# A change to a kernel

A Trainium2 kernel in raw Bass. Each change is traced through the code before it is run; then its result is given, and at the end why.

## The inputs

From the reference program:

~~~python
kernel_name = 'mk_decoder_postln_d4_seqx_r4_60b82e'
~~~

The reference program's inputs, by name, type and shape:

~~~text
x: float32 [8, 100, 256]
ctx_1024: float32 [8, 361, 256]
mask_SxS_bc0: bool [100, 100]
mask_Bx1xSxS2_ik0: int32 [8, 1, 100, 361]
L0_attn_Wq: float32 [256, 256]
L0_attn_Wk: float32 [256, 256]
L0_attn_Wv: float32 [256, 256]
L0_attn_Wo: float32 [256, 256]
L0_xattn_Wq: float32 [256, 256]
L0_xattn_bq: float32 [256]
L0_xattn_Wk: float32 [256, 256]
L0_xattn_bk: float32 [256]
L0_xattn_Wv: float32 [256, 256]
L0_xattn_bv: float32 [256]
L0_xattn_Wp: float32 [256, 256]
L0_xattn_bp: float32 [256]
L0_ffn_weight: float32 [256, 256]
L0_ffn_ln_gamma: float32 [256]
L0_ffn_ln_beta: float32 [256]
L1_attn_w_in: float32 [1024, 256]
L1_attn_w_conv: float32 [512, 1, 4]
L1_attn_w_xproj: float32 [96, 512]
L1_attn_w_dt: float32 [512, 64]
L1_attn_b_dt: float32 [512]
L1_attn_A_log: float32 [512, 16]
L1_attn_D: float32 [512]
L1_attn_w_out: float32 [256, 512]
L1_xattn_Wq: float32 [256, 1024]
L1_xattn_bq: float32 [1024]
L1_xattn_Wk: float32 [256, 1024]
L1_xattn_bk: float32 [1024]
L1_xattn_Wv: float32 [256, 1024]
L1_xattn_bv: float32 [1024]
L1_xattn_Wo: float32 [1024, 256]
L1_xattn_bo: float32 [256]
L1_ffn_wq: float32 [256, 256]
L1_ffn_wk: float32 [256, 256]
L1_ffn_wv: float32 [256, 256]
L1_ffn_wp: float32 [256, 256]
L1_ffn_wo: float32 [256, 256]
L1_ffn_ln1_g: float32 [256]
L1_ffn_ln1_b: float32 [256]
L1_ffn_ln2_g: float32 [256]
L1_ffn_ln2_b: float32 [256]
L1_ffn_sel_w: float32 [256, 32]
L1_ffn_keys: float32 [32, 256, 128]
L1_ffn_values: float32 [32, 128, 256]
L2_attn_norm_w: float32 [256]
L2_attn_Wq: float32 [256, 256]
L2_attn_Wk: float32 [256, 256]
L2_attn_Wv: float32 [256, 256]
L2_attn_Wbeta: float32 [8, 256]
L2_attn_bbeta: float32 [8]
L2_attn_Wig: float32 [8, 256]
L2_attn_big: float32 [8]
L2_attn_Wog: float32 [8, 256]
L2_attn_bog: float32 [8]
L2_attn_Wout: float32 [256, 256]
L2_attn_bout: float32 [256]
L2_xattn_Wq: float32 [256, 256]
L2_xattn_Wk: float32 [256, 256]
L2_xattn_Wv: float32 [256, 256]
L2_xattn_hist_W: float32 [256, 512]
L2_xattn_hist_b: float32 [512]
L2_xattn_hist_ln_g: float32 [512]
L2_xattn_hist_ln_b: float32 [512]
L2_xattn_ctx_W1: float32 [512, 128]
L2_xattn_ctx_b1: float32 [128]
L2_xattn_ctx_W2: float32 [128, 1]
L2_xattn_ctx_b2: float32 [1]
L2_xattn_kg_W1: float32 [512, 256]
L2_xattn_kg_b1: float32 [256]
L2_xattn_kg_ln_g: float32 [256]
L2_xattn_kg_ln_b: float32 [256]
L2_xattn_kg_W2: float32 [256, 144]
L2_xattn_kg_b2: float32 [144]
L2_xattn_proj_W: float32 [256, 256]
L2_xattn_proj_b: float32 [256]
L2_ffn_gate_w: float32 [15, 256]
L2_ffn_fc1_w: float32 [15, 512, 256]
L2_ffn_fc1_b: float32 [15, 512]
L2_ffn_geglu_mult: float32 [15, 256]
L2_ffn_fc2_w: float32 [15, 256, 256]
L2_ffn_fc2_b: float32 [15, 256]
L2_ffn_s_fc1_w: float32 [1024, 256]
L2_ffn_s_fc1_b: float32 [1024]
L2_ffn_s_geglu_mult: float32 [512]
L2_ffn_s_fc2_w: float32 [256, 512]
L2_ffn_s_fc2_b: float32 [256]
L3_attn_wqk: float32 [256, 256]
L3_attn_wov: float32 [256, 256]
L3_xattn_W_q: float32 [256, 256]
L3_xattn_W_k: float32 [256, 256]
L3_xattn_W_v: float32 [256, 256]
L3_xattn_W_o: float32 [256, 256]
L3_ffn_g_shared: float32 [256]
L3_ffn_W1_s: float32 [2, 256, 1024]
L3_ffn_b1_s: float32 [2, 1024]
L3_ffn_W2_s: float32 [2, 1024, 256]
L3_ffn_b2_s: float32 [2, 256]
L3_ffn_g_routed: float32 [256]
L3_ffn_W1_r: float32 [8, 256, 1024]
L3_ffn_b1_r: float32 [8, 1024]
L3_ffn_W2_r: float32 [8, 1024, 256]
L3_ffn_b2_r: float32 [8, 256]
L3_ffn_centroids: float32 [256, 8]
~~~

## The kernel

This version passes the check below. Parts that the changes do not touch are left out, as marked.

~~~python
from collections import namedtuple
from contextlib import ExitStack, contextmanager
import numpy as np
import concourse.bass as bass
import concourse.mybir as mybir
F32 = mybir.dt.float32
F32R = mybir.dt.float32r
I32 = mybir.dt.int32
U8 = mybir.dt.uint8
ALU = mybir.AluOpType
ACT = mybir.ActivationFunctionType
AX = mybir.AxisListType
B, S, D = 8, 100, 256
KEYS = 361
P = 128
KT = D // P
TOK = B * S
KROWS = 121
# ... lines 19 to 43 left out
NORM_SEMS = ["y_ready", "resid_ready", "stats_ready", "meanvar_ready", "vareps_ready", "rstd_ready",
             "xnew_ready", "xnew_turned", "x_stored", "affine_step"]
def norm_sum_vector(dve, st, s, y, x_b, bias, j=0):
# ... lines 47 to 54 left out
def norm_stats_vector(dve, st, s, j=0):
    dve.bn_stats(st.stats[:, j, :], st.resid[:, j, :]).then_inc(s.stats_ready, 1)
    dve.wait_ge(s.stats_ready, j + 1)
    dve.bn_aggr(st.meanvar[:, j, :], st.stats[:, j, :]).then_inc(s.meanvar_ready, 1)
def normalise_vector(dve, st, s, j=0, gain=None, shift=None):
    out = st.xnew[:, j, :]
    dve.wait_ge(s.rstd_ready, j + 1)
    step = dve.tensor_scalar(out, st.resid[:, j, :], st.meanvar[:, j, 0:1], st.rstd[:, j:j + 1], ALU.subtract, ALU.mult)
# ... lines 63 to 70 left out
def rstd_pool(pool, st, s, j=0, eps=1e-5):
    pool.wait_ge(s.meanvar_ready, j + 1)
    pool.tensor_scalar(st.vareps[:, j:j + 1], st.meanvar[:, j, 1:2], eps, None, ALU.add).then_inc(s.vareps_ready, 1)
    pool.wait_ge(s.vareps_ready, j + 1)
    pool.tensor_tensor(st.rstd[:, j:j + 1], st.vareps[:, j:j + 1], st.minus_half[0:S, 0:1], ALU.pow).then_inc(s.rstd_ready, 1)
def store_pool(pool, st, s, x_b, j=0):
    pool.wait_ge(s.xnew_ready, j + 1)
    pool.tensor_copy(x_b, st.xnew[:, j, :]).then_inc(s.x_stored, 1)
def turn_tensor(pe, st, s, bank, j=0):
    pe.wait_ge(s.xnew_ready, j + 1)
    for k in range(KT):
        last = pe.transpose(st.ps[:, bank, k * S:(k + 1) * S], st.xnew[:, j, k * P:(k + 1) * P], st.ident[0:S, 0:S])
    last.then_inc(s.xnew_turned, 1)
def store_scalar(act, st, s, bank, xt_b, j=0):
# ... lines 85 to 87 left out
    def sb(n, shape):
        return ctx.enter_context(nc.sbuf_tensor(f"{name}_{n}", shape, F32))
    wide = State()
    wide.ps, wide.ident, wide.minus_half, wide.xnew = st.ps, st.ident, st.minus_half, st.X
    wide.resid = sb("all_resid", [S, B, D])
# ... lines 93 to 102 left out
def attention(nc, st, name, heads, hd, cross, w, bias=None, plus_one=False, mask=None, mask_dram=None,
# ... lines 104 to 118 left out
    bias = bias or {}
# ... lines 120 to 126 left out
    t_bank = lambda n: s_banks + n % t_banks
# ... lines 128 to 145 left out
        for i, (kind, part) in enumerate(parts):
            table[-1 if j == 0 else (j - 1) * groups + i * (groups - 1) // len(parts)].append((kind, j, part))
    through = [x for n in sorted(table) for x in table[n] if x[0] not in ("o", "norm")]
    place = {x: c for c, x in enumerate(through)}
    side_bank = lambda x: 6 + place[x] % 2
    with ExitStack() as ctx:
        def sb(n, shape, dt=F32):
            return ctx.enter_context(nc.sbuf_tensor(f"{name}_{n}", shape, dt))
        norm = st if per_turn == TURN else all_batches(nc, ctx, st, f"{name}_heads")
# ... lines 155 to 157 left out
        q_pad = sb("q_pad", [P, 2, heads, S]) if hpt > 1 else None
        kT = sb("kT", [P, 2, nf, nk]) if not own else None
        nv = per_turn if width <= D else 2
        vals = sb("vals", [krows, nv, ktiles, width])
        probs = sb("probs", [S, n_probs, pg, nkp])
        probsT = sb("probsT", [krows, 2, pg * ktiles * S])
        nmax, rsum, rinv = sb("nmax", [S, per_turn, heads]), sb("rsum", [S, per_turn, heads]), sb("rinv", [S, per_turn, heads])
# ... lines 165 to 180 left out
            def _(pool):
                pool.memset(probs[:], 0.0).then_inc(s.buffers_cleared, 1)
                pool.memset(vals[:], 0.0).then_inc(s.buffers_cleared, 1)
                if conv:
                    pool.memset(sm[:], 0.0).then_inc(s.buffers_cleared, 1)
        sems = ["xcur_ready", "ctx_ready", "kern_ready", "side_ready", "side_copied0", "side_copied1", "q_rotated", "k_rotated", "rope_step",
                "q_spread", "scores_ready", "masked_ready", "max_ready", "exp_done", "probs_turned", "probsT_ready", "values_done",
                "rsum_ready", "rinv_ready", "o_ready", "mask_loaded", "mask_ready", "bd_loaded", "first_tap", "tap_done", "sm_ready",
                "pool_tap", "rows_dve", "summed", "x_summed", "bias_added"]
        with turns_of(nc, B // per_turn) as turn, stage_sems(nc, sems + NORM_SEMS) as s, nc.Block() as block:
# ... lines 191 to 215 left out
            def x_b(j):
                return st.X[:, batch(j), :]
# ... lines 218 to 406 left out
            def _(act):
                def copy_out(x):
# ... lines 409 to 416 left out
                    elif kind in ("k", "rk"):
# ... lines 418 to 420 left out
                        if "k" in bias:
                            step = act.activation(to, st.ps[:, bank, 0:nk], ACT.Identity, bias=bias["k"][:, part:part + 1])
                        else:
                            step = act.activation(to, st.ps[:, bank, 0:nk], ACT.Copy)
                    elif kind == "v":
                        t, col = part
                        rows = min(krows, nk - t * krows)
                        step = act.activation(vals[0:rows, j % nv, t, col:col + vw], st.ps[0:rows, bank, 0:vw], ACT.Copy)
                    elif kind == "turn_o":
                        n = min(4, nf - part)
                        step = act.activation(oT[:, j % 2, part:part + n, :], tiles(n), ACT.Copy)
                    elif kind == "turn_x":
                        step = act.activation(inner.turned[:, :, batch(j), :] if inner else st.XT[:, :, batch(j), :], tiles(KT), ACT.Copy)
# ... lines 434 to 445 left out
                def exponentials(n):
# ... lines 447 to 465 left out
            def _(dve):
                def copy_out(x):
                    kind, j, part = x
# ... lines 469 to 477 left out
                    elif kind == "v":
                        t, col = part
                        rows = min(krows, nk - t * krows)
                        dve.tensor_tensor(vals[0:rows, j % nv, t, col:col + vw], st.ps[0:rows, bank, 0:vw], bias["v"][0:rows, col:col + vw],
                                          ALU.add).then_inc(copied, 1)
                    else:
                        resid = norm.resid[:, j, :]
# ... lines 485 to 510 left out
                def maxima(n):
# ... lines 512 to 516 left out
                    rows = score_tile(n)
                    if masked:
# ... lines 519 to 533 left out
                        rows = s_sb[:, n % 2]
                    dve.tensor_reduce(nmax[:, j, g * pg:(g + 1) * pg], rows, AX.X, ALU.max, negate=True).then_inc(s.max_ready, 1)
                def outputs(j):
                    sums = rsum[:, j, :]
                    dve.wait_ge(s.exp_done, (j + 1) * heads)
                    if plus_one:
                        dve.tensor_scalar(sums, sums, 1.0, None, ALU.add).then_inc(s.rsum_ready, 1)
                        dve.wait_ge(s.rsum_ready, j + 1)
                    dve.reciprocal(rinv[:, j, :], sums).then_inc(s.rinv_ready, 1)
                    dve.wait_ge(s.rinv_ready, j + 1)
                    dve.wait_ge(s.values_done, (j + 1) * groups)
# ... lines 545 to 549 left out
                    last.then_inc(s.o_ready, 1)
                for n in sorted(table):
# ... lines 552 to 559 left out
                    if conv and 0 <= n - lag < steps:
                        maxima(n - lag)
                    for x in table[n]:
                        if x[0] == "o":
                            outputs(x[1])
                        elif x[0] == "norm":
# ... lines 566 to 571 stand in the diff
    wt = st.w["f2w"]
    with ExitStack() as ctx:
        def sb(n, shape, dt=F32):
            return ctx.enter_context(nc.sbuf_tensor(f"l0f_{n}", shape, dt))
# ... lines 576 to 582 left out
        with stage_sems(nc, ["ones_set", "wabs_ready", "wsum_ready", "beta_step", "stats_done", "mv_done",
# ... lines 584 to 595 left out
            def _(pe):
                pe.wait_ge(s.ones_set, 1)
                pe.wait_ge(s.wabs_ready, 1)
                pe.matmul(st.ps[:, 0, 0:1], ones[:], wabs[:], start=True, stop=True).then_inc(s.wsum_ready, 1)
            @block.vector
            def _(dve):
                dve.tensor_reduce(wabs[:], wt, AX.X, ALU.add, apply_absolute_value=True).then_inc(s.wabs_ready, 1)
# ... lines 603 to 641 left out
            def _(pool):
                for j in range(B):
                    rstd_pool(pool, wide, s, j)
# ... lines 645 to 658 left out
            def _(act):
                for j in range(B):
                    act.wait_ge(s.xq_turned, j + 1)
                    act.activation(xqT[:, j], st.ps[:, j, 0:KT * S].rearrange("p (k t) -> p k t", k=KT), ACT.Copy).then_inc(s.xqT_ready, 1)
                for j in range(B):
                    store_scalar(act, wide, s, j, st.XT[:, :, j, :], j)
# ... lines 665 to 673 left out
def l1_attn(nc, st, dram):
    DIN, NS, R, TAPS = 512, 16, 64, 4
    M = DIN // P
    HALF = TOK // 2
# ... lines 678 to 684 left out
    with ExitStack() as ctx:
        def sb(n, shape, dt=F32):
            return ctx.enter_context(nc.sbuf_tensor(f"l1a_{n}", shape, dt))
# ... lines 688 to 691 left out
        with ExitStack() as ctx2:
            def sb2(n, shape, dt=F32):
                return ctx2.enter_context(nc.sbuf_tensor(f"l1a_{n}", shape, dt))
# ... lines 695 to 701 left out
                def _(pool):
                    pool.memset(hpad[:], 0.0).then_inc(s.hpad_zero, 1)
                    pool.wait_ge(s.a_done, 1)
                    pool.tensor_scalar(st.w["m_alog"], st.w["m_alog"], -1.0, None, ALU.mult).then_inc(s.a_negative, 1)
# ... lines 706 to 790 left out
        with ExitStack() as ctx2:
            def sb2(n, shape):
                return ctx2.enter_context(nc.sbuf_tensor(f"l1a_{n}", shape, F32))
# ... lines 794 to 877 left out
            def _(pool):
                for j in range(B):
                    rstd_pool(pool, wide, s, j)
# ... lines 881 to 889 left out
            def _(act):
                for j in range(B):
                    store_scalar(act, wide, s, j, st.XT[:, :, j, :], j)
            @block.vector
            def _(dve):
                all_norms_vector(dve, wide, s, lambda j: norm_sum_vector(dve, wide, s, st.ps[0:S, j, 0:D], st.X[:, j, :], None, j))
GATE_SEMS = ["logits_ready", "score_ready", "score_step", "top_ready", "picked_ready", "left_ready", "gate_step",
             "gate_ready", "gate_turned", "gateT_stored", "first_loaded"]
class Gate:
    def __init__(self, nc, ctx, name, experts, top, ones_in_front, ones_behind, turns_per_gate=1):
        def sb(n, shape):
            return ctx.enter_context(nc.sbuf_tensor(f"{name}_{n}", shape, F32))
# ... lines 902 to 904 left out
        self.scores = sb("scores", [S, B, experts + self.marks])
# ... lines 906 to 952 left out
def experts(nc, st, name, kind, units, weights_in, gate, gate_row, inputs, b2):
    HALF = TOK // 2
# ... lines 955 to 962 left out
    with ExitStack() as ctx:
        def sb(n, shape, dt=F32):
            return ctx.enter_context(nc.sbuf_tensor(f"{name}_{n}", shape, dt))
# ... lines 966 to 974 left out
        sems = ["gates_stored", "weights_loaded0", "weights_loaded1", "gates_loaded0", "gates_loaded1", "w_cut", "w_split", "x_cut", "x_split",
                "h_ready", "gelu_done", "prod_done", "hg_gated", "hg_cut", "hg_ready", "y_done", "y_copied"]
# ... lines 977 to 984 left out
            def col(sl, i):
                return biases[sl][:, i:i + 1]
# ... lines 987 to 1148 left out
            def _(pool):
                for j in range(B):
                    rstd_pool(pool, wide, s, j)
# ... lines 1152 to 1160 left out
            def _(act):
                for j in range(B):
                    store_scalar(act, wide, s, j, st.XT[:, :, j, :], j)
            @block.vector
            def _(dve):
                all_norms_vector(dve, wide, s, lambda j: norm_sum_vector(dve, wide, s, st.ps[0:S, j, 0:D], st.X[:, j, :], None, j))
# ... lines 1167 to 1169 left out
        sb = lambda n, shape: ctx.enter_context(nc.sbuf_tensor(f"l2f_{n}", shape, F32))
        st.yT = sb("yT", [P, KT, TOK])
# ... lines 1172 to 1176 left out
            def _(sp):
                landing.sync_first(sp, s)
            @block.gpsimd
            def _(pool):
                gate.pool_marks(pool, s)
            @block.tensor
            def _(pe):
                gate.tensor_logits(pe, st, s, st.XT, st.w["f8gate"].rearrange("p (k e) -> p k e", k=KT))
                gate.tensor_turn(pe, st, s)
            @block.scalar
            def _(act):
                act.wait_ge(s.score_step, 2)
                act.activation(raw[:], raw[:], ACT.Exp).then_inc(s.exp_done, 1)
                gate.scalar_store(act, st, s)
# ... lines 1191 to 1219 left out
        sb = lambda n, shape: ctx.enter_context(nc.sbuf_tensor(f"l3f_{n}", shape, F32))
        st.yT = sb("yT", [P, KT, TOK])
# ... lines 1222 to 1226 left out
            def _(sp):
                landing.sync_first(sp, s)
            @block.gpsimd
            def _(pool):
                gate.pool_marks(pool, s)
            @block.tensor
            def _(pe):
                gate.tensor_logits(pe, st, s, st.XT, st.w["f11gate"].rearrange("p (k e) -> p k e", k=KT))
                gate.tensor_turn(pe, st, s)
            @block.scalar
            def _(act):
                act.wait_ge(s.logits_ready, 1)
                act.wait_ge(s.marks_set, 1)
                act.activation(gate.scores[:, :, 0:E], gate.logits(st), ACT.Sigmoid).then_inc(s.score_ready, 1)
                gate.scalar_store(act, st, s)
# ... lines 1242 to 1255 left out
                def _(pool):
                    for j in range(B):
                        pool.wait_ge(s.sq_ready, j + 1)
                        pool.tensor_scalar(ms[:, j:j + 1], ss[:, j:j + 1], 1.0 / D, EPS, ALU.mult, ALU.add).then_inc(s.ms_ready, 1)
                        pool.wait_ge(s.ms_ready, j + 1)
                        pool.tensor_tensor(rrms[:, j:j + 1], ms[:, j:j + 1], st.minus_half[0:S, :], ALU.pow).then_inc(s.rms_ready, 1)
                @block.tensor
                def _(pe):
                    for j in range(B):
                        pe.wait_ge(s.xn_ready, j + 1)
                        for k in range(KT):
                            last = pe.transpose(st.ps[:, j, k * S:(k + 1) * S], xn[:, j, k * P:(k + 1) * P], st.ident[0:S, 0:S])
                        last.then_inc(s.xn_turned, 1)
# ... lines 1269 to 1292 left out
    E, TOP, H = 32, 4, 16
# ... lines 1294 to 1300 left out
        sb = lambda n, shape: ctx.enter_context(nc.sbuf_tensor(f"l1f_{n}", shape, F32))
        st.yT = sb("yT", [P, KT, TOK])
# ... lines 1303 to 1318 left out
                        def _(pool):
                            for j in range(B):
                                rstd_pool(pool, wide, s, j)
# ... lines 1322 to 1375 left out
                    def _(dve):
                        for n in range(0, TURN * pairs, 2):
                            copy_bd(dve, n)
# ... lines 1379 to 1391 left out
                    def _(act):
                        for n in range(1, TURN * pairs, 2):
                            copy_bd(act, n)
# ... lines 1395 to 1415 left out
            def _(sp):
                landing.sync_first(sp, s)
            @block.gpsimd
            def _(pool):
                gate.pool_marks(pool, s)
            @block.tensor
            def _(pe):
                gate.tensor_logits(pe, st, s, x2T, st.w["f5sel"].rearrange("p (k e) -> p k e", k=KT))
                gate.tensor_turn(pe, st, s)
            @block.scalar
            def _(act):
                act.wait_ge(s.logits_ready, 1)
                act.wait_ge(s.marks_set, 1)
                act.activation(gate.scores[:, :, 0:E], gate.logits(st), ACT.Sigmoid).then_inc(s.score_ready, 1)
                gate.scalar_store(act, st, s)
            @block.vector
            def _(dve):
                out, scores, left = gate.vector_pick(dve, s)
                dve.tensor_tensor(out, scores, left, ALU.subtract).then_inc(s.gate_ready, 1)
# ... lines 1435 to 1437 left out
def l2_attn(nc, st, dram):
    H, HD, EPS = 8, 32, 1e-6
# ... lines 1440 to 1447 left out
    with ExitStack() as ctx:
        def sb(n, shape):
            return ctx.enter_context(nc.sbuf_tensor(f"l2a_{n}", shape, F32))
# ... lines 1451 to 1453 left out
        q_pad = sb("q_pad", [P, TURN, H, S])
# ... lines 1455 to 1460 left out
            def _(pool):
                pool.memset(beta_pad[:], 0.0).then_inc(s.first_zero, 1)
        sems = ["sq_ready", "ms_ready", "rms_ready", "h_ready", "h_turned", "hT_ready", "vg_ready", "qk_ready", "rqk_ready",
                "vg_done", "gates_done", "qk_done", "rope_step", "rotated", "q_spread", "beta_turned", "beta_done", "f_ready",
                "entries_ready", "decay_ready", "scores_ready", "weighed_ready", "heads_done", "o_ready", "o_turned", "oT_ready"]
# ... lines 1466 to 1606 left out
def l2_xattn(nc, st, dram):
    H, C, TAPS, NT, EPS = 16, 512, 9, 3, 1e-5
# ... lines 1609 to 1613 left out
    rows = [min(KROWS, KEYS - t * KROWS) for t in range(NT)]
    with ExitStack() as ctx:
        sb = lambda n, shape, dt=F32: ctx.enter_context(nc.sbuf_tensor(f"l2x_{n}", shape, dt))
        kern = sb("kern", [P, B, W2])
        keep, mask_add = sb("keep", [S, S]), sb("mask_add", [S, S])
        with ExitStack() as ctx2:
# ... lines 1620 to 1631 left out
                def _(sp):
                    sp.dma_start(hist_rows[:], dram["hist_rows"]).then_inc(s.hist_rows_loaded, 16)
                    sp.wait_ge(s.hist_rows_loaded, 16)
                @block.gpsimd
                def _(pool):
                    pool.memset(hmv[:], 1.0).then_inc(s.buffers_set, 1)
                    pool.memset(pcol[:], 0.0).then_inc(s.buffers_set, 1)
# ... lines 1639 to 1763 left out
            sems = ["k1_ready", "kp_step", "kvar_done", "krstd_done", "kp_normed", "kp_done", "kp_turned", "kpT_done", "k2_ready", "kern_step",
                    "kern_exp", "kern8_done", "spread_ready", "spread_act", "mask_loaded", "rows_loaded", "keep_done"]
            with stage_sems(nc, sems) as s, nc.Block() as block:
                @block.sync
                def _(sp):
                    sp.dma_start(net_rows[:], dram["kernel_net_rows"]).then_inc(s.rows_loaded, 16)
                    sp.dma_start(m_u8[:], dram["self_mask"]).then_inc(s.mask_loaded, 16)
                @block.gpsimd
                def _(pool):
                    pool.wait_ge(s.kp_step, 3)
                    pool.tensor_scalar(kvar[:], kmv[:, 1:2], EPS, None, ALU.add).then_inc(s.kvar_done, 1)
                    pool.wait_ge(s.kvar_done, 1)
                    pool.tensor_tensor(krstd[:], kvar[:], st.minus_half[0:B, :], ALU.pow).then_inc(s.krstd_done, 1)
# ... lines 1777 to 1805 left out
                def _(dve):
# ... lines 1807 to 1821 left out
                    dve.tensor_reduce(kmax[:], kern8[:], AX.X, ALU.max).then_inc(s.kern_step, 1)
                    dve.wait_ge(s.kern_step, 2)
                    dve.tensor_tensor(kern8[:], kern8[:], kmax[:].unsqueeze(2).to_broadcast([B, H, TAPS]), ALU.subtract).then_inc(s.kern_step, 1)
                    dve.wait_ge(s.kern_exp, 1)
                    dve.tensor_reduce(ksum[:], kern8[:], AX.X, ALU.add).then_inc(s.kern_step, 1)
                    dve.wait_ge(s.kern_step, 4)
                    dve.reciprocal(kmax[:], ksum[:]).then_inc(s.kern_step, 1)
                    dve.wait_ge(s.kern_step, 5)
                    dve.tensor_tensor(kern8[:], kern8[:], kmax[:].unsqueeze(2).to_broadcast([B, H, TAPS]), ALU.mult).then_inc(s.kern8_done, 1)
# ... lines 1831 to 1834 left out
        shift = [st.shift[0:S, r:r + S] for r in range(3)]
        conv = Convolution(kern=kern, shift=shift, keep=keep[:], mask=mask_add[:])
        attention(nc, st, "l2x_a", H, 16, False, weights(st, "a7"), bias={"o": st.w["a7bo"]}, conv=conv, per_turn=B)
def k_major(w):
    n_in, n_out = w.shape
    return w.reshape(n_in // P, P, n_out).transpose(1, 0, 2).reshape(P, -1)
def per_partition(v):
    return v.reshape(-1, P).T
def on_all(v):
    return np.broadcast_to(v.reshape(1, -1), (P, v.size))
def tables():
    out = {}
    out["ident"] = np.eye(P, dtype=np.float32)
    causal = np.triu(np.ones((S, S), bool), 1)
# ... lines 1849 to 1854 stand in the diff
    inv = 1.0 / (10000.0 ** (np.arange(0, 16, 2, dtype=np.float32) / np.float32(16)))
    freq = np.outer(np.arange(KEYS, dtype=np.float32), inv.astype(np.float32)).astype(np.float32)
    angle = np.concatenate([freq, freq], 1)[:, np.arange(P) % 16].T
    sign = np.where(np.arange(P) % 16 < 8, -1.0, 1.0).astype(np.float32)[:, None]
    return np.cos(angle).astype(np.float32), (np.sin(angle) * sign).astype(np.float32)
# ... lines 1860 to 1872 left out
def rows_on_partitions(*parts):
    rows = np.concatenate(parts)
# ... lines 1875 to 1877 left out
def expert_units(a):
    keys, values = a["L1_ffn_keys"], a["L1_ffn_values"]
# ... lines 1880 to 1883 left out
    sw, sb, sm = a["L2_ffn_s_fc1_w"], a["L2_ffn_s_fc1_b"], a["L2_ffn_s_geglu_mult"]
# ... lines 1885 to 1887 left out
    mult = np.concatenate([a["L2_ffn_geglu_mult"], np.stack([sm[:f], sm[f:]])])
# ... lines 1889 to 1897 left out
def pack_plan():
    T = lambda n: (lambda a: k_major(a[n].T))
    N = lambda n: (lambda a: k_major(a[n]))
    col = lambda n: (lambda a: per_partition(a[n]))
    row = lambda n: (lambda a: on_all(a[n]))
    plan = [[] for _ in range(12)]
# ... lines 1904 to 1912 stand in the diff
               ("m_dt", 512, lambda a: np.concatenate([a["L1_attn_w_dt"].T, np.zeros((64, 512), np.float32)])),
               ("m_bdt", 4, col("L1_attn_b_dt")),
               ("m_alog", 64, lambda a: a["L1_attn_A_log"].reshape(4, P, 16).transpose(1, 0, 2).reshape(P, 64)),
               ("m_d", 4, col("L1_attn_D")), ("m_out", 1024, T("L1_attn_w_out"))]
# ... lines 1917 to 1935 left out
               ("f8b2", 256, lambda a: rows_on_partitions(a["L2_ffn_fc2_b"], a["L2_ffn_s_fc2_b"][None]))]
    plan[11] = [("f11gate", 16, N("L3_ffn_centroids")), ("f11gs", 2, col("L3_ffn_g_shared")), ("f11gr", 2, col("L3_ffn_g_routed")),
                ("f11b2", 256, lambda a: rows_on_partitions(a["L3_ffn_b2_s"], a["L3_ffn_b2_r"]))]
    plan[9] = [("a9q", 512, N("L3_attn_wqk")), ("a9o", 512, N("L3_attn_wov"))]
    plan[10] = [("a10q", 512, T("L3_xattn_W_q")), ("a10k", 512, T("L3_xattn_W_k")),
# ... lines 1941 to 1947 stand in the diff
        "x_features": a["x"].reshape(B, S, KT, P).transpose(3, 2, 0, 1),
        "ctx_features": a["ctx_1024"].reshape(B, KEYS, KT, P).transpose(3, 0, 2, 1),
        "key_mask": a["mask_Bx1xSxS2_ik0"].reshape(B, S, KEYS),
        "self_mask": a["mask_SxS_bc0"],
# ... lines 1952 to 1962 left out
def program(nc, dram, out, stages):
    plan = pack_plan()
    st = State()
    with ExitStack() as ctx:
        def sb(n, shape, dt=F32):
            return ctx.enter_context(nc.sbuf_tensor(n, shape, dt))
        st.X = sb("X", [S, B, D])
        st.XT = sb("XT", [P, KT, B, S])
        st.ctxT = sb("ctxT", [P, B, KT, KEYS])
        st.ps = ctx.enter_context(nc.psum_tensor("ps", [P, 8, BANK], F32))
        st.resid, st.xnew = sb("resid", [S, TURN, D]), sb("xnew", [S, TURN, D])
        st.stats, st.meanvar = sb("stats", [S, TURN, 6]), sb("meanvar", [S, TURN, 2])
        st.vareps, st.rstd = sb("vareps", [S, TURN]), sb("rstd", [S, TURN])
# ... lines 1976 to 1982 stand in the diff
        region = [sb(f"weights{r}", [P, size[r]]) for r in range(2)]
        packs = {}
        for i in stages:
            at = 0
# ... lines 1987 to 1990 left out
        start_loaded = ctx.enter_context(nc.semaphore("start_loaded"))
        half_set = ctx.enter_context(nc.semaphore("half_set"))
        pack_loaded = {i: ctx.enter_context(nc.semaphore(f"pack{i}_loaded")) for i in packs}
        x_out = ctx.enter_context(nc.semaphore("x_out"))
        with nc.Block() as block:
            @block.sync
            def _(sp):
                sp.dma_start(st.X[:], dram["x_tokens"]).then_inc(start_loaded, 16)
                sp.dma_start(st.XT[:], dram["x_features"]).then_inc(start_loaded, 16)
                sp.dma_start(st.tables[:], dram["tables"]).then_inc(start_loaded, 16)
                sp.dma_start(packs[stages[0]], dram[f"pack{stages[0]}"]).then_inc(pack_loaded[stages[0]], 16)
                sp.dma_start(st.ctxT[:], dram["ctx_features"]).then_inc(start_loaded, 16)
                sp.wait_ge(start_loaded, 64)
            @block.gpsimd
            def _(pool):
                pool.memset(st.minus_half[:], -0.5).then_inc(half_set, 1)
# ... lines 2007 to 2009 left out
                def _(sp, n=n, i=i):
                    if n + 1 < len(stages):
                        nxt = stages[n + 1]
                        sp.dma_start(packs[nxt], dram[f"pack{nxt}"]).then_inc(pack_loaded[nxt], 16)
                    sp.wait_ge(pack_loaded[i], 16)
            STAGES[i](nc, st, dram)
        with nc.Block() as block:
            @block.sync
            def _(sp):
                sp.dma_start(out.rearrange("b t d -> t b d"), st.X[:]).then_inc(x_out, 16)
                sp.wait_ge(x_out, 16)
def weights(st, prefix):
    view = lambda n: st.w[prefix + n].rearrange("p (k n) -> p k n", k=KT) if prefix + n in st.w else None
    return Attention(q=view("q"), k=view("k"), v=view("v"), o=st.w[prefix + "o"].rearrange("p (m n) -> p m n", n=D))
# ... lines 2024 to 2031 stand in the diff
def l3_xattn(nc, st, dram):
    view = lambda n: st.w[n].rearrange("p (k n) -> p k n", k=KT)
    rope = Rotation(cos=st.w["a10cos"], sin=st.w["a10sin"], q=view("a10rq"), k=view("a10rk"))
    attention(nc, st, "l3x", 16, 16, True, weights(st, "a10"), mask_dram=dram["key_mask"], rope=rope, per_turn=B)
def scaled_query_bias(nc, st, prefix, scale):
    bq = st.w[prefix + "bq"]
    with stage_sems(nc, ["bias_scaled"]) as s, nc.Block() as block:
        @block.vector
        def _(dve):
            dve.tensor_scalar(bq, bq, scale, None, ALU.mult).then_inc(s.bias_scaled, 1)
# ... lines 2042 to 2056 left out
~~~

## The check

Each version is built for the chip and then run in the instruction-level simulator with its race detector on. The run must end, and the outputs must be finite and agree with the reference within bounds. A version can fail by a data race, a semaphore race, a deadlock, NaN or inf, wrong values, a read of memory that it has not written, or a refusal by the build. The simulator fills memory that was never written with NaN and refuses most reads of bytes that still belong to an earlier tile.

## Change 1, to the kernel above

~~~diff
--- before.py
+++ after.py
@@ -566,6 +566,320 @@
                             normalise_vector(dve, norm, s, x[1], *((inner.gain, inner.shift) if inner else ()))
                         elif copied_by(x) == "dve":
                             copy_out(x)
+QUADS = 4
+PER_QUAD = 4
+SLOT = 32
+def quad_attention(nc, st, name, w, bias=None, plus_one=False):
+    H, HD = 16, 16
+    quads = B * QUADS
+    T = 3
+    rows = [min(KROWS, KEYS - t * KROWS) for t in range(T)]
+    S_BANK, T_BANK, O_BANK, SIDE = 0, 4, 6, 7
+    HALF = B // 2
+    with ExitStack() as ctx:
+        def sb(n, shape, dt=F32):
+            return ctx.enter_context(nc.sbuf_tensor(f"{name}_{n}", shape, dt))
+        norm = all_batches(nc, ctx, st, f"{name}_heads")
+        q_pad = sb("q_pad", [P, 2, KT, B, S])
+        kT = sb("kT", [P, 2, KT, KEYS])
+        vals = sb("vals", [KROWS, 2, T, QUADS, PER_QUAD, SLOT])
+        probs = sb("probs", [S, 2, PER_QUAD, T * KROWS])
+        probsT = sb("probsT", [KROWS, 2, T, PER_QUAD * S])
+        nmax = sb("nmax", [S, 2, PER_QUAD])
+        o_raw, o_inv = sb("o_raw", [P, 2, QUADS * S]), sb("o_inv", [P, 2, QUADS * S])
+        o_norm = sb("o_norm", [P, 2, QUADS * S])
+        q_shift = sb("q_shift", [P, 2, KT])
+        sems = ["vals_set", "probs_set", "shift_set", "x_biased",
+                "q_ready", "q_copied", "k_ready", "k_copied", "v_ready", "v_copied",
+                "scores_ready", "max_ready", "exp_done", "turned", "t0_copied", "t1_copied", "t2_copied", "values_done",
+                "raw_copied", "sums_ready", "inv_ready", "o_ready", "y_added"]
+        with stage_sems(nc, sems + NORM_SEMS) as s, nc.Block() as block:
+            x_b = lambda j: st.X[:, j, :]
+            heads_bank = lambda r: st.ps[0:S, S_BANK + r, 0:KEYS]
+            pair_tile = lambda a: st.ps[0:S, S_BANK + 2 * a:S_BANK + 2 * a + 2, 0:KEYS]
+            t_bank = lambda n, t: T_BANK + (T * n + t) % 2
+            o_tile = st.ps[:, O_BANK, 0:QUADS * S]
+            side = st.ps[:, SIDE]
+            def front_bank(kind, j, part):
+                if j > 0:
+                    return SIDE
+                return {"q": 0, "k": 2, "v": 4}[kind] + part
+            items = {n: {1: [], 2: [], 3: []} for n in range(-1, quads + 8)}
+            for j in range(1, B):
+                n = (j - 1) * QUADS
+                items[n][1].append(("k", j, 0))
+                items[n][3].append(("k", j, 1))
+                items[n + 2][2].append(("v", j, 0))
+                items[n + 2][3].append(("v", j, 1))
+                items[n + 3][1].append(("v", j, 2))
+            for m in range(KT):
+                items[1 + m][1].append(("q", 1, m))
+            for j in range(B):
+                n = j * QUADS
+                items[n + 5][3].append(("sums", j, 0))
+                items[n + 6][1].append(("y", j, 0))
+                items[n + 8][2].append(("turn_x", j, 0))
+            side_order = [x for n in sorted(items) for c in (1, 2, 3) for x in items[n][c]]
+            before = dict(zip(side_order[1:], side_order[:-1]))
+            def wait_side(pe, x):
+                if x not in before:
+                    return
+                kind, j, part = before[x]
+                if kind == "q":
+                    pe.wait_ge(s.q_copied, 2 * (KT * j + part + 1))
+                elif kind == "k":
+                    pe.wait_ge(s.k_copied, KT * j + part + 1)
+                elif kind == "v":
+                    pe.wait_ge(s.v_copied, T * j + part + 1)
+                elif kind == "sums":
+                    pe.wait_ge(s.inv_ready, j + 1)
+                elif kind == "y":
+                    pe.wait_ge(s.y_added, j + 1)
+                else:
+                    pe.wait_ge(s.x_stored, j + 1)
+            @block.gpsimd
+            def _(pool):
+                pool.memset(probs[:], 0.0).then_inc(s.probs_set, 1)
+                pool.memset(vals[:], 1.0).then_inc(s.vals_set, 1)
+                for j in range(B):
+                    if bias:
+                        pool.tensor_tensor(norm.resid[:, j, :], x_b(j), bias["o"][0:S, :], ALU.add).then_inc(s.x_biased, 1)
+                for j in range(B):
+                    rstd_pool(pool, norm, s, j)
+            @block.tensor
+            def _(pe):
+                def project(x):
+                    kind, j, part = x
+                    bank = front_bank(kind, j, part)
+                    if kind == "q":
+                        for k in range(KT):
+                            last = pe.matmul(st.ps[:, bank, 0:HALF * S], w.q[:, k, part * P:(part + 1) * P], st.XT[:, k, j * HALF:(j + 1) * HALF, :],
+                                             start=(k == 0), stop=(k == KT - 1))
+                        last.then_inc(s.q_ready, 1)
+                    elif kind == "k":
+                        for k in range(KT):
+                            last = pe.matmul(st.ps[:, bank, 0:KEYS], w.k[:, k, part * P:(part + 1) * P], st.ctxT[:, j, k, :],
+                                             start=(k == 0), stop=(k == KT - 1))
+                        last.then_inc(s.k_ready, 1)
+                    else:
+                        for k in range(KT):
+                            last = pe.matmul(st.ps[0:rows[part], bank, 0:D], st.ctxT[:, j, k, part * KROWS:part * KROWS + rows[part]], w.v[:, k, :],
+                                             start=(k == 0), stop=(k == KT - 1))
+                        last.then_inc(s.v_ready, 1)
+                def on_the_side(x):
+                    kind, j, part = x
+                    wait_side(pe, x)
+                    if kind in ("q", "k", "v"):
+                        project(x)
+                    elif kind == "sums":
+                        pe.wait_ge(s.raw_copied, j + 1)
+                        pe.matmul(side[:, 0:QUADS * S], st.spread16, o_raw[:, j % 2, :], start=True, stop=True).then_inc(s.sums_ready, 1)
+                    elif kind == "y":
+                        pe.wait_ge(s.o_ready, j + 1)
+                        for u in range(QUADS):
+                            last = pe.matmul(side[0:S, 0:D], o_norm[:, j % 2, u * S:(u + 1) * S], w.o[:, u, :], start=(u == 0), stop=(u == QUADS - 1))
+                        last.then_inc(s.y_ready, 1)
+                    else:
+                        pe.wait_ge(s.xnew_ready, j + 1)
+                        for k in range(KT):
+                            last = pe.transpose(side[:, k * S:(k + 1) * S], st.X[:, j, k * P:(k + 1) * P], st.ident[0:S, 0:S])
+                        last.then_inc(s.xnew_turned, 1)
+                def scores(n, a):
+                    j, u = divmod(n, QUADS)
+                    m, par = divmod(u, 2)
+                    if u == 0 and a == 0:
+                        pe.wait_ge(s.q_copied, 2 * KT * (j // HALF + 1))
+                    if par == 0 and a == 0:
+                        pe.wait_ge(s.k_copied, KT * j + m + 1)
+                    if n > 0:
+                        pe.wait_ge(s.exp_done, 2 * (n - 1) + a + 1)
+                    for r in (2 * a, 2 * a + 1):
+                        group = slice(SLOT * r, SLOT * (r + 1))
+                        last = pe.matmul(heads_bank(r), q_pad[group, par, m, j, :], kT[group, j % 2, m, :], start=True, stop=True,
+                                         tile_position=(SLOT * r, 0))
+                    last.then_inc(s.scores_ready, 1)
+                def turn(n, t):
+                    if t == 0:
+                        pe.wait_ge(s.exp_done, 2 * n + 2)
+                        if n == 0:
+                            pe.wait_ge(s.v_copied, 2)
+                        else:
+                            pe.wait_ge(s.t1_copied, n)
+                    elif t == 1:
+                        if n > 0:
+                            pe.wait_ge(s.t2_copied, n)
+                    else:
+                        pe.wait_ge(s.t0_copied, n + 1)
+                    for r in range(PER_QUAD):
+                        last = pe.transpose(st.ps[0:KROWS, t_bank(n, t), r * S:(r + 1) * S], probs[:, n % 2, r, t * KROWS:(t + 1) * KROWS],
+                                            st.ident[0:S, 0:S])
+                    last.then_inc(s.turned, 1)
+                def values(n):
+                    j, u = divmod(n, QUADS)
+                    pe.wait_ge(s.t0_copied, n + 1)
+                    pe.wait_ge(s.t1_copied, n + 1)
+                    pe.wait_ge(s.t2_copied, n + 1)
+                    if u == 0:
+                        pe.wait_ge(s.v_copied, T * (j + 1))
+                        if j > 0:
+                            pe.wait_ge(s.raw_copied, j)
+                    for t in range(T):
+                        for r in range(PER_QUAD):
+                            last = pe.matmul(st.ps[SLOT * r:SLOT * (r + 1), O_BANK, u * S:(u + 1) * S], vals[:, j % 2, t, u, r, :],
+                                             probsT[:, n % 2, t, r * S:(r + 1) * S], start=(t == 0), stop=(t == T - 1),
+                                             tile_position=(0, SLOT * r))
+                    last.then_inc(s.values_done, 1)
+                for m in range(KT):
+                    project(("k", 0, m))
+                for m in range(KT):
+                    project(("q", 0, m))
+                for t in range(T):
+                    project(("v", 0, t))
+                for n in range(quads + 8):
+                    if n < quads:
+                        scores(n, 0)
+                    if 0 <= n - 2 < quads:
+                        values(n - 2)
+                    for x in items[n][1]:
+                        on_the_side(x)
+                    if n < quads:
+                        scores(n, 1)
+                    if 0 <= n - 1 < quads:
+                        turn(n - 1, 0)
+                        turn(n - 1, 1)
+                    for x in items[n][2]:
+                        on_the_side(x)
+                    if 0 <= n - 1 < quads:
+                        turn(n - 1, 2)
+                    for x in items[n][3]:
+                        on_the_side(x)
+            @block.scalar
+            def _(act):
+                def copy_out(x):
+                    kind, j, part = x
+                    if kind == "k":
+                        act.wait_ge(s.k_ready, KT * j + part + 1)
+                        ps = st.ps[:, front_bank(kind, j, part), 0:KEYS]
+                        if bias:
+                            step = act.activation(kT[:, j % 2, part, :], ps, ACT.Identity, bias=bias["k"][:, part:part + 1])
+                        else:
+                            step = act.activation(kT[:, j % 2, part, :], ps, ACT.Copy)
+                        step.then_inc(s.k_copied, 1)
+                    elif kind == "turn_x":
+                        act.wait_ge(s.xnew_turned, j + 1)
+                        act.activation(st.XT[:, :, j, :], side[:, 0:KT * S].rearrange("p (k t) -> p k t", k=KT), ACT.Copy).then_inc(s.x_stored, 1)
+                def exponentials(n, a):
+                    act.wait_ge(s.max_ready, 2 * n + a + 1)
+                    if a == 0 and n == 0:
+                        act.wait_ge(s.probs_set, 1)
+                    if a == 0 and n >= 2:
+                        act.wait_ge(s.turned, T * (n - 1))
+                    for r in (2 * a, 2 * a + 1):
+                        last = act.activation(probs[:, n % 2, r, 0:KEYS], heads_bank(r), ACT.Exp, bias=nmax[:, n % 2, r:r + 1])
+                    last.then_inc(s.exp_done, 1)
+                def copy_turned(n, t):
+                    act.wait_ge(s.turned, T * n + t + 1)
+                    if n >= 2:
+                        act.wait_ge(s.values_done, n - 1)
+                    act.activation(probsT[:, n % 2, t, :], st.ps[0:KROWS, t_bank(n, t), 0:PER_QUAD * S], ACT.Copy).then_inc((s.t1_copied, s.t2_copied)[t - 1], 1)
+                for m in range(KT):
+                    copy_out(("k", 0, m))
+                for n in range(quads + 8):
+                    if 0 <= n - 2 < quads:
+                        copy_turned(n - 2, 2)
+                    if n < quads:
+                        exponentials(n, 0)
+                    if n >= QUADS + 1 and (n - QUADS - 1) % QUADS == 0 and (n - QUADS - 1) // QUADS < B:
+                        j = (n - QUADS - 1) // QUADS
+                        act.wait_ge(s.values_done, QUADS * (j + 1))
+                        act.activation(o_raw[:, j % 2, :], o_tile, ACT.Identity, bias=st.plus16 if plus_one else 0.0).then_inc(s.raw_copied, 1)
+                    for x in items[n][1]:
+                        copy_out(x)
+                    if 0 <= n - 1 < quads:
+                        copy_turned(n - 1, 1)
+                    if n < quads:
+                        exponentials(n, 1)
+                    for c in (2, 3):
+                        for x in items[n][c]:
+                            copy_out(x)
+            @block.vector
+            def _(dve):
+                def copy_out(x):
+                    kind, j, part = x
+                    if kind == "q":
+                        dve.wait_ge(s.q_ready, KT * j + part + 1)
+                        ps = st.ps[:, front_bank(kind, j, part), 0:HALF * S].rearrange("p (b t) -> p b t", t=S)
+                        for par in range(2):
+                            out = q_pad[:, par, part, j * HALF:(j + 1) * HALF, :]
+                            if bias:
+                                step = dve.tensor_scalar(out, ps, st.quarter16[:, par:par + 1], q_shift[:, par, part:part + 1], ALU.mult, ALU.add)
+                            else:
+                                step = dve.tensor_scalar(out, ps, st.quarter16[:, par:par + 1], None, ALU.mult)
+                            step.then_inc(s.q_copied, 1)
+                    elif kind == "v":
+                        dve.wait_ge(s.v_ready, T * j + part + 1)
+                        if j == 0 and part == 0:
+                            dve.wait_ge(s.vals_set, 1)
+                        n = rows[part]
+                        out = vals[0:n, j % 2, part, :, :, 0:HD].rearrange("k u r d -> k (u r) d")
+                        ps = st.ps[0:n, front_bank(kind, j, part), 0:D].rearrange("k (h d) -> k h d", d=HD)
+                        if bias:
+                            step = dve.tensor_tensor(out, ps, bias["v"][0:n, :].rearrange("k (h d) -> k h d", d=HD), ALU.add)
+                        else:
+                            step = dve.tensor_copy(out, ps)
+                        step.then_inc(s.v_copied, 1)
+                    elif kind == "sums":
+                        dve.wait_ge(s.sums_ready, j + 1)
+                        dve.reciprocal(o_inv[:, j % 2, :], side[:, 0:QUADS * S]).then_inc(s.inv_ready, 1)
+                        dve.wait_ge(s.inv_ready, j + 1)
+                        dve.tensor_tensor(o_norm[:, j % 2, :], o_raw[:, j % 2, :], o_inv[:, j % 2, :], ALU.mult).then_inc(s.o_ready, 1)
+                    elif kind == "y":
+                        dve.wait_ge(s.y_ready, j + 1)
+                        if bias:
+                            dve.wait_ge(s.x_biased, j + 1)
+                        dve.tensor_tensor(norm.resid[:, j, :], side[0:S, 0:D], norm.resid[:, j, :] if bias else x_b(j), ALU.add).then_inc(s.y_added, 1)
+                        dve.wait_ge(s.y_added, j + 1)
+                        norm_stats_vector(dve, norm, s, j)
+                if bias:
+                    for par in range(2):
+                        dve.tensor_scalar(q_shift[:, par, :], bias["q"], st.quarter16[:, par:par + 1], None, ALU.mult).then_inc(s.shift_set, 1)
+                    dve.wait_ge(s.shift_set, 2)
+                for m in range(KT):
+                    copy_out(("q", 0, m))
+                for t in range(T):
+                    copy_out(("v", 0, t))
+                for n in range(quads + 8):
+                    if n < quads:
+                        maxima(dve, s, nmax, pair_tile, n, 0)
+                    for x in items[n][1]:
+                        copy_out(x)
+                    if n < quads:
+                        maxima(dve, s, nmax, pair_tile, n, 1)
+                    if 0 <= n - 1 < quads:
+                        dve.wait_ge(s.turned, T * (n - 1) + 1)
+                        if n - 1 >= 2:
+                            dve.wait_ge(s.values_done, n - 2)
+                        dve.tensor_copy(probsT[:, (n - 1) % 2, 0, :], st.ps[0:KROWS, t_bank(n - 1, 0), 0:PER_QUAD * S]).then_inc(s.t0_copied, 1)
+                    for c in (2, 3):
+                        for x in items[n][c]:
+                            copy_out(x)
+                    if n % QUADS == 3 and n >= QUADS + 3 and (n - QUADS - 3) // QUADS < B:
+                        normalise_vector(dve, norm, s, (n - QUADS - 3) // QUADS)
+def maxima(dve, s, nmax, pair_tile, n, a):
+    dve.wait_ge(s.scores_ready, 2 * n + a + 1)
+    if a == 0 and n >= 2:
+        dve.wait_ge(s.exp_done, 2 * (n - 1))
+    dve.tensor_reduce(nmax[:, n % 2, 2 * a:2 * a + 2], pair_tile(a), AX.X, ALU.max, negate=True).then_inc(s.max_ready, 1)
+def of_quads(w):
+    order = quad_heads()
+    return w.reshape(w.shape[0], 16, 16)[:, order].reshape(w.shape[0], -1)
+def quad_heads():
+    return [8 * m + 2 * r + par for m in range(KT) for par in range(2) for r in range(PER_QUAD)]
+def quad_rows(w):
+    out = np.zeros((PER_QUAD, SLOT, QUADS, D), w.dtype)
+    heads = w.reshape(16, 16, D)[quad_heads()].reshape(QUADS, PER_QUAD, 16, D)
+    out[:, :16] = heads.transpose(1, 2, 0, 3)
+    return out.reshape(P, QUADS * D)
 def l0_ffn(nc, st, dram):
     QB, EPS, LN_EPS = 128.0, 1e-5, 1e-3
     ROUND = 12582912.0
@@ -1849,6 +2163,10 @@
     out["shift"] = np.eye(P, S + 2, 1, dtype=np.float32)
     for hd in (16, 64):
         out[f"head_mask{hd}"] = (np.arange(P)[:, None] // hd == np.arange(P // hd)[None, :]).astype(np.float32)
+    slot = np.arange(P) % SLOT
+    out["quarter16"] = np.stack([np.where(slot // 16 == par, 0.25, 0.0) for par in range(2)], 1).astype(np.float32)
+    out["plus16"] = (slot >= 16).astype(np.float32)[:, None]
+    out["spread16"] = (np.arange(P)[:, None] == np.arange(P)[None, :] // SLOT * SLOT + 16).astype(np.float32)
     out["causal"] = np.concatenate([np.where(causal, MASKED, 0.0), np.zeros((P - S, S))]).astype(np.float32)
     return out
 def rope_of_16():
@@ -1904,9 +2222,9 @@
     plan[0] = [("a0q", 512, T("L0_attn_Wq")), ("a0k", 512, T("L0_attn_Wk")),
                ("a0v", 512, T("L0_attn_Wv")), ("a0o", 512, T("L0_attn_Wo"))]
     plan[1] = [("a1q", 512, T("L0_xattn_Wq")), ("a1k", 512, T("L0_xattn_Wk")),
-               ("a1v", 512, T("L0_xattn_Wv")), ("a1o", 512, T("L0_xattn_Wp")),
+               ("a1v", 512, lambda a: k_major(of_quads(a["L0_xattn_Wv"].T))), ("a1o", QUADS * D, lambda a: quad_rows(a["L0_xattn_Wp"].T)),
                ("a1bq", 2, col("L0_xattn_bq")),
-               ("a1bk", 2, col("L0_xattn_bk")), ("a1bv", 256, row("L0_xattn_bv")), ("a1bo", 256, row("L0_xattn_bp"))]
+               ("a1bk", 2, col("L0_xattn_bk")), ("a1bv", 256, lambda a: on_all(of_quads(a["L0_xattn_bv"][None]))), ("a1bo", 256, row("L0_xattn_bp"))]
     plan[2] = [("f2w", 512, N("L0_ffn_weight")), ("f2g", 256, row("L0_ffn_ln_gamma")), ("f2b", 256, row("L0_ffn_ln_beta"))]
     plan[3] = [("m_in", 2048, T("L1_attn_w_in")), ("m_conv", 16, lambda a: a["L1_attn_w_conv"].reshape(4, P, 4).transpose(1, 0, 2).reshape(P, 16)),
                ("m_xproj", 384, T("L1_attn_w_xproj")),
@@ -1941,7 +2259,8 @@
                 ("a10v", 512, T("L3_xattn_W_v")), ("a10o", 512, T("L3_xattn_W_o")),
                 ("a10cos", KEYS, lambda a: rope_of_16()[0]), ("a10sin", KEYS, lambda a: rope_of_16()[1]), ("a10rq", 512, lambda a: k_major(swap_halves(a["L3_xattn_W_q"].T, 16))), ("a10rk", 512, lambda a: k_major(swap_halves(a["L3_xattn_W_k"].T, 16)))]
     return plan
-TABLES = [("ident", P), ("causal", S), ("shift", S + 2), ("head_mask16", P // 16), ("head_mask64", P // 64)]
+TABLES = [("ident", P), ("causal", S), ("shift", S + 2), ("head_mask16", P // 16), ("head_mask64", P // 64),
+          ("quarter16", 2), ("plus16", 1), ("spread16", P)]
 def lay_out(a):
     out = {
         "x_tokens": a["x"].transpose(1, 0, 2),
@@ -1976,7 +2295,7 @@
         st.minus_half = sb("minus_half", [P, 1])
         st.tables = sb("tables_sb", [P, sum(n for _, n in TABLES)])
         ends = np.cumsum([n for _, n in TABLES])
-        st.ident, st.causal, st.shift, heads16, heads64 = (st.tables[:, int(end) - n:int(end)] for (_, n), end in zip(TABLES, ends))
+        st.ident, st.causal, st.shift, heads16, heads64, st.quarter16, st.plus16, st.spread16 = (st.tables[:, int(end) - n:int(end)] for (_, n), end in zip(TABLES, ends))
         st.head_mask = {16: heads16, 64: heads64}
         st.w = {}
         size = [max([sum(n for _, n, _ in plan[i]) for i in stages if i % 2 == r] + [1]) for r in range(2)]
@@ -2024,8 +2343,8 @@
 def l0_attn(nc, st, dram):
     attention(nc, st, "l0a", 16, 16, False, weights(st, "a0"), mask=st.causal[0:S, :], per_turn=B)
 def l0_xattn(nc, st, dram):
-    bias = scaled_query_bias(nc, st, "a1", 0.25)
-    attention(nc, st, "l0x", 16, 16, True, weights(st, "a1"), bias=bias, plus_one=True, per_turn=B)
+    bias = {n: st.w["a1b" + n] for n in "qkvo"}
+    quad_attention(nc, st, "l0x", weights(st, "a1"), bias=bias, plus_one=True)
 def l1_xattn(nc, st, dram):
     bias = scaled_query_bias(nc, st, "a4", 0.125)
     attention(nc, st, "l1x", 16, 64, True, weights(st, "a4"), bias=bias)
~~~

### Trace

1. Hunks in order.
   - Hunk 1 adds `quad_attention`, `maxima`, `of_quads`, `quad_heads` and `quad_rows`. PSUM use: banks 0-3 scores, 4-5 transposes, 6 outputs, 7 side.
   - Hunk 2 adds tables `quarter16`, `plus16`, `spread16`.
   - Hunk 3 repacks `a1v`, `a1o` (1024 wide) and `a1bv`.
   - Hunks 4 and 5 widen `TABLES` and unpack it.
   - Hunk 6 routes `l0_xattn` to the new function, with unscaled biases.

2. Head layout. q and k are not permuted. For part m, partition 32r+16par+d is head 8m+2r+par, which is what `quad_heads` lists for u=2m+par. `quarter16` zeroes the other half of each 32-slot, so a K=32 product over the group gives one head, scaled by 0.25. The bias is `q_shift` = bq*quarter16, also scaled. `of_quads` orders v columns as (u r) d, matching `"k u r d -> k (u r) d"`. `quad_rows` gives row 32r+d, column block u. These agree.

3. Values. `vals` is set to 1.0, and columns 16-31 stay 1. Output partitions 32r+16..31 hold the sum of probs, and `plus16` adds 1 there. The softmax gets +1 against exp(score-max), as in the old `plus_one`. `spread16` as lhsT selects row 32r+16 for each output partition of that slot, which is the sum. Padding: probs columns 361-362 stay 0 from the memset; the third tile has rows=119, and rows 119-120 of `vals` are 1 times probs 0, so finite. o_norm rows 16-31 are 1 and meet zero rows of `w.o`. `weights(st,"a1").o` rearranges 1024 columns to m=4. The values agree.

4. Shapes. `pair_tile` [100,2,361] reduced over X gives [100,2], with `nmax` slice [100,2]. ACT's Exp uses `nmax[:, n%2, r:r+1]`, [100,1]. q projection: 400 columns of fp32, within a bank. Transposes to [121, 400] within a bank. `o_raw` is [128,400]. The `spread16` matmul has K=128, M=128. `bias=... 0.0` is not used here because `plus_one` is True. `side[0:S,0:D]` accumulates over 4 u. `q_shift[:, par, :]` [P,2] from `bias["q"]` [P,2] with scalar [P,1]. Are all legal? `rinv`-like operands start at partition 0. The `quarter16[:, par:par+1]` pointer scalars are fp32. Score matmuls with `tile_position=(32r,0)`: operands start at partition 32r, K=32, M=100, output bank r. Each row tile has its own bank; the Trainium skill's PSUM page says that different row tiles are not able to access the same bank at the same time.

5. Column tiles in the value matmuls: lhsT is [121,32], output partitions 32r..32r+31, bank 6, `tile_position=(0,32r)`. Groups: for each u, t runs outside r. `start` at t=0 clears the bits of the bank on quadrant r only; the later t=1,2 set and add at columns u. Quadrants are independent, and the earlier u columns are complete, with data kept. K=121 spans all four row groups, so there is no row-tile conflict. Closed.

6. Order of `scores` and bank reuse. scores(n,a) waits exp_done ≥ 2(n-1)+a+1, i.e. Exp of (n-1,a), which follows its max_ready. Front: q uses banks 0,1; k banks 2,3; v banks 4,5,6. scores(0,0) waits q_copied ≥ 4 and k_copied ≥ 1. Is k part 1 in bank 3 copied before scores(0,1) writes banks 2,3? That step has only the exp_done wait when n>0. For n=0,a=1, k(0,0) in bank 2 was covered by k_copied≥1, but bank 3 (k part 1) is not covered by any wait on PE: before scores(0,1) stand scores(0,0) and items[0][1].

7. items[0][1] for j=1: n=0, so `items[0][1]` holds ("k",1,0), emitted after scores(0,0) and before scores(0,1). Its `wait_side`: is it first in side_order? items[-1] is empty and items[0][1] has one entry, so it is the first and has no wait. It writes bank 7 and `project` waits on nothing. So scores(0,1), r=3, writes bank 3 while ACT's copy of k(0,1) from bank 3 need not have ended on PE's view.

8. Could another chain order it? PE's waits before scores(0,1): q_copied ≥ 4 from DVE, whose waits are q_ready and shift_set; k_copied ≥ 1 from ACT's first copy. ACT's second copy, `copy_out(("k",0,1))`, is issued right after the first and increments k_copied to 2. The matmul of r=3 starts with no wait for 2. DVE does `q_copied` from q_ready 1 and 2, independent of ACT's second copy. So nothing orders ACT's read of bank 3, columns 0:361, against PE's write of `heads_bank(3)`, partitions 0-99, columns 0:361. The race detector would see a WAR across engines. Does r=2 or r=3 read kT part 1? No, m=0 there. So no dependency helps.

9. Is a count reading of line `KT * j + m + 1` different? With j=0,m=0 it is 1; u=0 → divmod(0,2)=(0,0). Confirmed as 1. At n=2 the wait becomes 2, too late. For v in banks 4-6: turn(0,0) waits v_copied ≥ 2, covering banks 4 and 5; bank 6 is covered by values(0) at 3. Those fronts are explicitly guarded, while bank 3 has none.

10. The other accesses, briefly. Is k(1,0) into kT slot 1 safe: first use. k(2,0) rewrites slot 0, part 0 by ACT at n=4, after exponentials(4,0), which follow scores(4,0), after all scores of j=0; closed by max_ready. q part copies for j≥4 are written at n=1,2 into other batches. vals slot 0 for j=2 is written by DVE at n=6 block 2, after waiting `values_done` ≥ n-2 = 4 for the t0 copy at n=6: values of quads 0-3 done; closed. probs slot reuse waits turned ≥ 3(n-1), so turn of n-2 is done.

11. Transposes: the bank rotation is (3n+t)%2: n=0 gives 4,5,4; n=1 gives 5,4,5. turn(1,0) on bank 5 follows t1_copied ≥ 1; turn(1,1) on bank 4 waits t2_copied ≥ 1; turn(1,2) on 5 waits t0_copied ≥ 2. Correct. ACT at iteration n copies t2 of n-2 first, while PE's turn(n-2,2) was at n-1; no cycle. O-bank: values(4) at PE n=6 waits raw_copied ≥ 1; ACT does it at n=5 after values_done ≥ 4, at PE n=5; no cycle.

12. Side: turn_x(0) at n=8 block 2 waits xnew_ready; DVE normalises at n=7 end, after rstd. In PE, items[9] etc. follow through `wait_side`. "y" copied waits y_added j+1, incremented once per j. XT is written at turn_x while q(1) projection of all tokens was already at n=1,2; PE q_ready precedes. Closed.

13. Forecast: the deciding place is the missing wait between ACT's copy of k(0,1) out of bank 3 and `scores(0, 1)` into bank 3. ACT's Identity copy of 361 columns runs directly after the first copy, whereas the PE must pass two score matmuls and four k-part matmuls, so timing may hide it; but a detector that judges by ordering would flag it regardless. This is a PSUM access pair that no semaphore orders, met at the first quad, ahead of anything else found.

Verdict before the run: it fails with a data race (chance of passing: 14 in 100).

### Result

The version failed with a data race.

~~~text
PsumBankConflict: PSUM bank conflict (core 0): PE WRITE(ps) and the earlier Activation READ(ps) both use PSUM bank 3, partitions 0-31, and nothing orders them: the earlier instruction is Activation instruction #178 and engine PE is only synchronized with Activation instructions through #177.
Prior Instruction I-3195 : ACT Activation wait:S[k_ready]>=2 out=[dt.float32@l0x_kT_set+361:[[1444, 128], [1, 361]]] in=[dt.float32@ps_set+1536:[[4096, 128], [1, 361]], dt.float32@weights1_set+2563:[[5155, 128], [1, 1]], 1, 0] func=ActivationFunctionType.Identity  update:S[k_copied]++1
Current Instruction I-1763 :  PE Matmult out=[dt.float32@ps_set+1536:[[4096, 100], [1, 361]]] in=[dt.float32@l0x_kT_set+138624:[[1444, 32], [1, 361]], dt.float32@l0x_q_pad_set+307200:[[3200, 32], [1, 100]]] start_tensor_calc=True stop_tensor_calc=True tile_size=(32, 128) tile_position=(96, 0)  update:S[scores_ready]++1
~~~

## Trying a fix

Steps 6 to 8 found this. Activation #178 is the second front copy, from bank 3 into `kT` offset 361; `scores(0, 1)` overwrites the bank at `tile_position=(96, 0)`, with PE synchronized only through #177. PE must wait for `k_copied` 2 there. A wait before the pair spares `scores(0, 0)`.

~~~diff
--- before.py
+++ after.py
@@ -692,4 +692,6 @@
                     if par == 0 and a == 0:
                         pe.wait_ge(s.k_copied, KT * j + m + 1)
+                    if n == 0 and a == 1:
+                        pe.wait_ge(s.k_copied, KT)
                     if n > 0:
                         pe.wait_ge(s.exp_done, 2 * (n - 1) + a + 1)
~~~

The second increment of `k_copied` belongs to the copy out of bank 3, so the new wait orders that read before the r=3 matmul. ACT issues both front copies before its loop and they need only `k_ready` 1 and 2, so no cycle arises. The other front banks have waits already, and later score tiles wait for `exp_done`. The remaining risk is a fault further on in the long new pipeline, or in its values, that this stop hid. Chance of passing: 85 in 100.

The patched version passed the check.

The run confirms that the wait orders bank 3's evacuation before its reuse, and that no second fault fails the check; the patched version was not run on a chip. The patch cures the fault and keeps the whole change. It gives up only the chance for `scores(0, 1)` to start before the second front copy ends; `scores(0, 0)` and all later quads keep their waits.

## Why change 1 failed

The deciding rule is in the message and on the Trainium skill's PSUM page: a PE write and an ACT read of one bank and quadrant need an order. Before the change `l0_xattn` called `attention`, whose PE lines are left out, so what ordered its banks is not shown. On a chip (not run) an overlap would raise `PSUM_COLLISION` and could corrupt the copied keys; timing might hide it, but no line of the failing version prevents it.

The trace in hindsight. Steps 6 to 9 decided it: they found the wait value 1, bank 3 uncovered, and no other chain from ACT's second copy to PE. The result confirms that finding.

Step 13 is false in "four k-part matmuls": between `scores(0, 0)` and `scores(0, 1)` stands only `("k", 1, 0)`, whose loop over `KT` = 2 issues two matmuls. The finding does not depend on that count. Step 12 is also wrong in "q(1) projection of all tokens": `("q", 1, m)` projects batches 4 to 7 only, and the prologue's `("q", 0, m)` projects the rest; both come before the first `turn_x`, so the step's conclusion stands.

The bank rotations, slot waits and semaphore counts in steps 10 and 11 hold, and the patched version leaves those lines alone and passes. The finding rested on no left-out lines; step 12 does lean on the end of `normalise_vector`, which is left out, for the increment of `xnew_ready`.

To carry over. When prologue results share PSUM banks with the main loop's tiles, check for each bank that the first loop write is ordered, by a wait or a chain of waits, after that bank's own evacuation, especially where the steady-state wait is skipped at n=0.
